# A change to a kernel

A Trainium2 kernel in Tile for eight cores. Each change is traced through the code before it is run; then its result is given, and at the end why.

## The inputs

From the reference program:

~~~python
kernel_name = 'mk_adaln_d1_jaxref_r8_61d2ea'
~~~

The reference program's inputs, by name, type and shape, before any split over the cores:

~~~text
L0_attn_x: bfloat16 [4, 512, 128]
L0_attn_Wd_q_w: bfloat16 [128, 64]
L0_attn_Wd_q_b: bfloat16 [64]
L0_attn_Wu_q_w: bfloat16 [64, 128]
L0_attn_Wu_q_b: bfloat16 [128]
L0_attn_Wq_r_w: bfloat16 [64, 128]
L0_attn_Wq_r_b: bfloat16 [128]
L0_attn_Wk_r_w: bfloat16 [128, 128]
L0_attn_Wk_r_b: bfloat16 [128]
L0_attn_Wd_kv_w: bfloat16 [128, 64]
L0_attn_Wd_kv_b: bfloat16 [64]
L0_attn_Wu_k_w: bfloat16 [64, 128]
L0_attn_Wu_k_b: bfloat16 [128]
L0_attn_Wu_v_w: bfloat16 [64, 128]
L0_attn_Wu_v_b: bfloat16 [128]
L0_attn_Wo_w: bfloat16 [128, 128]
L0_attn_Wo_b: bfloat16 [128]
L0_ffn_Wg: bfloat16 [128, 8]
L0_ffn_W1: bfloat16 [8, 128, 512]
L0_ffn_b1: bfloat16 [8, 512]
L0_ffn_W2: bfloat16 [8, 512, 128]
L0_ffn_b2: bfloat16 [8, 128]
L0_c: bfloat16 [4, 128]
L0_wmod: bfloat16 [128, 768]
~~~

## The kernel

This version passes the check below. Parts that the changes do not touch are left out, as marked.

~~~python
from contextlib import ExitStack
import numpy as np
import concourse.bass as bass
from concourse import mybir
F32, BF, F16, I32 = mybir.dt.float32, mybir.dt.bfloat16, mybir.dt.float16, mybir.dt.int32
ALU = mybir.AluOpType
ACT = mybir.ActivationFunctionType
AX = mybir.AxisListType
GROUP = [list(range(8))]
D, S, NQ, H, HD, E, FF = 128, 512, 256, 16, 8, 8, 512
TOPK = 512
NT = 64
SLACK = 0.125
SAFE = 80.0
BIAS_MM = {1, 4, 7, 10, 13}
WARM1, WARM2 = 9, 0
def input_shard_spec():
    return {"L0_attn_x": (("core_a", "core_b"), None, None), "L0_c": (("core_a", "core_b"), None)}
def _consts():
    import ml_dtypes
    p = np.arange(128)
    hb = (p[:, None] // 8 == p[None, :] // 8).astype(float)
    oz = np.zeros((128, 4, 32))
    for r in range(4):
        oz[:, r, 8 * r : 8 * r + 8] = 1
# ... lines 26 to 33 stand in the diff
    rope = np.stack([cs - 1, cs - 1, -sn, sn])
    rope = rope.astype(np.float32)
    rope = np.ascontiguousarray(rope.reshape(4, 2, 128, 2).transpose(0, 1, 3, 2)).reshape(4, S)
    sel = np.zeros((4, 32))
    sel[0, 0] = sel[1, 1] = sel[2, 0] = sel[3, 1] = 1
    iota = np.repeat(np.arange(1, NT + 1)[:, None], 16, 1).reshape(1, -1)
    iota = np.broadcast_to(iota, (128, NT * 16)).astype(ml_dtypes.bfloat16)
    return c16, c32, rope, sel.astype(np.float16), iota
def kernel(tc, ins, outs):
    nc = tc.nc
    pe, act, dve, pool, sp = nc.tensor, nc.scalar, nc.vector, nc.gpsimd, nc.sync
    A = {k[len("L0_") :]: v for k, v in ins.items()}
    out = outs[0]
    c16_h, c32_h, rope_h, sel_h, iota_h = _consts()
    c16_d = nc.inline_tensor(c16_h, name="k_c16")
    c32_d = nc.inline_tensor(c32_h, name="k_c32")
    rope_d = nc.inline_tensor(rope_h, name="k_rope")
    sel_d = nc.inline_tensor(sel_h, name="k_sel")
    iota_d = nc.inline_tensor(iota_h, name="k_iota")
    row = lambda ap: ap[:].rearrange("(o n) -> o n", o=1)
    with ExitStack() as es:
        sb = es.enter_context(tc.sbuf_pool(name="sb", bufs=1))
        def T(shape, dt, name):
# ... lines 57 to 85 stand in the diff
        sp.dma_start(out=wkr[:], in_=A["attn_Wk_r_w"][:, :])
        wq2 = T([64, 2, 128], BF, "wq2")
# ... lines 88 to 99 stand in the diff
        sp.dma_start(out=sel[:], in_=sel_d[:, :])
        wo = T([128, 128], BF, "wo")
        sp.dma_start(out=wo[:], in_=A["attn_Wo_w"][:, :])
        bo = T([1, 128], BF, "bo")
        sp.dma_start(out=bo[:], in_=row(A["attn_Wo_b"]))
        w1 = T([128, E, FF], BF, "w1")
        w2 = T([128, E, 4, 128], BF, "w2")
        for i in range(2):
            e = slice(4 * i, 4 * i + 4)
# ... lines 109 to 115 stand in the diff
        wg = T([128, E], BF, "wg")
        sp.dma_start(out=wg[:], in_=A["ffn_Wg"][:, :])
        b2 = T([E, 128], BF, "b2")
        sp.dma_start(out=b2[:], in_=A["ffn_b2"][:, :])
        iota = T([128, NT, 16], BF, "iota")
        sp.dma_start(out=iota[:].rearrange("p a b -> p (a b)"), in_=iota_d[:, :])
        pid_pe = nc.tensor.partition_id()
        off_pe = nc.tensor.snap((pid_pe % 2) * NQ)
        pid_pool = nc.gpsimd.partition_id()
        off_pool = nc.gpsimd.snap((pid_pool % 2) * NQ)
        nhalf_pool = nc.gpsimd.snap((pid_pool % 2) * 2)
        xof = T([128, 2, 128], F32, "xof")
        ones16 = T([128, 128], F16, "ones16")
        dve.memset(ones16[:], 1.0)
        eps = T([128, 1], F32, "eps")
        dve.memset(eps[:], 1e-5)
        onesb = T([128, 256], BF, "onesb")
        dve.memset(onesb[:], 1.0)
        brw = T([128, 3, 128], BF, "brw")
        dve.memset(brw[:, 0, :], 1.0078125 / TOPK / NT)
# ... lines 136 to 143 stand in the diff
        QM0 = T([32, NQ], F16, "QM0")
        modc = T([128, 4], F32, "modc")
        gab = T([128, 2, 128], F16, "gab")
        wog = T([128, 128], F16, "wog")
        bog = T([1, 128], F16, "bog")
# ... lines 149 to 164 stand in the diff
        ropeq = T([4, NQ], F32, "ropeq")
        scc = T([128, 128], F16, "scc")
        hT = T([128, S], F16, "hT")
# ... lines 168 to 177 stand in the diff
        first = set()
        def scores(g):
            us, sc = groups[g], SC(g)
            for t in range(2):
                for i, (h, half) in enumerate(us):
                    j, r = h // 4, h % 4
                    kt = 2 * half + t
# ... lines 185 to 217 stand in the diff
            agg(0)
            dve.bn_stats(st[:, 2, :], xt[:, 2, :])
            agg(1)
            dve.bn_stats(st[:, 3, :], xt[:, 3, :])
            agg(2)
            dve.tensor_copy(ccf[:], ccol[:])
            agg(3)
            dve.tensor_scalar(sce[:], sce[:], 1.0, None, ALU.add)
            lnv = T([128, 4], F32, "lnv")
            act.activation(lnv[:], mv[:, :, 1], ACT.Ln, bias=eps[:], scale=1.0)
# ... lines 228 to 361 stand in the diff
                dve.tensor_copy(gr[:], aux[:, 0:256])
                pool.tensor_scalar(gs[:], gr[:], 0.0, 2.0, ALU.is_ge, ALU.mult)
                pool.tensor_scalar(gs[:], gs[:], -1.0, None, ALU.add)
# ... lines 365 to 370 stand in the diff
                pool.tensor_tensor(wog[:], wo[:], gab[:, 0, :], ALU.mult)
                pool.tensor_tensor(bog[:], bof[:], gab[0:1, 0, :], ALU.mult)
            def fold_b1():
                pe.matmul(aux[:, 0:32], lhsT=b1r[:], rhs=ident[0:32, 0:32], start=True, stop=True, **MM)
                dve.tensor_copy(b1c[:], aux[:, 0:32])
            def fold_w2(e):
# ... lines 377 to 401 stand in the diff
                    qall = s3.tile([128, NQ], F16, name="qall")
                    dve.tensor_tensor(qall[:], QM[:, 0, :], QM[:, 1, :], ALU.add)
                    dve.tensor_tensor(qall[:], qall[:], QM[:, 2, :], ALU.add)
                    dve.tensor_tensor(qall[:], qall[:], QM[:, 3, :], ALU.add)
                    vt = s3.tile([128, 4, 128], F16, name="vt")
                    for n in range(4):
                        vzn = vz[:, n].rearrange("p h m -> p (h m)")
                        vzv = bass.AP(vzn.tensor, vzn.offset, [list(vzn.ap[0]), [128, 4], [40, 4], [1, 8]])
                        dve.tensor_copy(vt[:, n, :].rearrange("p (j r d) -> p j r d", j=4, r=4), vzv)
                    hcol = s3.tile([128, 1], F32, name="hcol")
                    mx = s3.tile([128, 2], F32, name="mx")
                    mh = s3.tile([128, 2, 128], BF, name="mh")
# ... lines 414 to 419 stand in the diff
                        for qt in range(2):
                            pe.matmul(sps, lhsT=qh[:, 128 * qt : 128 * qt + 128], rhs=KT[:], start=True, stop=True, **MM)
                            dve.reduce_max(mx[:, qt : qt + 1], sps, axis=AX.X)
                            dve.tensor_scalar(mh[:, qt, :], ident[:], mx[:, qt : qt + 1], -1.0, ALU.mult, ALU.mult)
                        for kt in range(4):
                            for qt in range(2):
                                q = slice(128 * qt, 128 * qt + 128)
                                pe.matmul(sc3[:, q], lhsT=KT[:, 128 * kt : 128 * kt + 128], rhs=qh[:, q], start=True, stop=False, **MM)
                                pe.matmul(sc3[:, q], lhsT=ones16[:], rhs=mh[:, qt, :], start=False, stop=True, **MM)
                            act.activation(pt3[:], sc3, ACT.Exp, scale=1.0 / 12)
                            pe.matmul(num3, lhsT=vt[:, kt, :], rhs=pt3[:], start=kt == 0, stop=kt == 3, **MM)
# ... lines 431 to 455 stand in the diff
            warm(WARM1)
        with tc.psum_pool(name="p4", bufs=1) as p4:
            HP = lambda shape, dt=F32: p4.tile(shape, dt, name="hp", bufs=3)
            MS = lambda shape: p4.tile(shape, F32, name="ms", bufs=1)
            ypb = [p4.tile([128, 512], F32, name=f"yp{i}") for i in range(4)]
            yp = lambda e, n: ypb[(0, 0, 1, 1, 2, 2, 3, 0)[e]][:, 256 * ((0, 1, 0, 1, 0, 1, 0, 0)[e]) + 128 * n : 256 * ((0, 1, 0, 1, 0, 1, 0, 0)[e]) + 128 * n + 128]
            st2 = T([128, 2, 6], F32, "st2")
            mv2 = T([128, 2, 2], F32, "mv2")
            for n in range(2):
                dve.bn_stats(st2[:, n, :], x1[:, n, :])
            for n in range(2):
                dve.bn_aggr(mv2[:, n, :], st2[:, n, :])
            ln2 = T([128, 2], F32, "ln2")
            act.activation(ln2[:], mv2[:, :, 1], ACT.Ln, bias=eps[:], scale=1.0)
            rs2 = T([128, 2], F32, "rs2")
            act.activation(rs2[:], ln2[:], ACT.Exp, scale=-0.5)
            xn2 = T([128, 2, 128], F16, "xn2")
            h2 = T([128, NQ], F16, "h2")
            wm = MS([128, 256])
            warm(WARM2, wm)
            h2p = [HP([128, 128]) for _ in range(2)]
            lgp = HP([128, 2, E])
            for n in range(2):
                dve.tensor_scalar(xn2[:, n, :], x1[:, n, :], mv2[:, n, 0:1], rs2[:, n : n + 1], ALU.subtract, ALU.mult)
                pe.matmul(h2p[n][:], lhsT=xn2[:, n, :], rhs=ident[:], start=True, stop=True, **MM)
            warm(2, wm)
            for n in range(2):
                q = slice(128 * n, 128 * n + 128)
                dve.tensor_scalar(h2[:, q], h2p[n][:], modc[:, 3:4], modc[:, 2:3], ALU.mult, ALU.add)
                pe.matmul(lgp[:, n, :], lhsT=h2[:, q], rhs=wg[:], start=True, stop=True, **MM)
            lg = T([128, E, 2], F32, "lg")
            dve.tensor_copy(lg[:], lgp[:].rearrange("p n e -> p e n"))
            lx = T([128, 8, 2], F32, "lx")
            with tc.collective(replica_groups=GROUP, shared_outs=[lx[:]], sems=1) as cc:
                (recv,) = cc.sems
                cc.remote_dma_broadcast_einops(lx[:], lg[:], remote_sem=recv, rearrange="R p S n -> S p R n")
                cc.wait_inc(recv, 16, acquire=[lx[:]])
            gt = T([128, E, 2], F32, "gt")
            mk = T([128, 8, 2], F32, "mk")
            msk = T([128, 8, 2], F32, "msk")
            rr = [T([128, 16], F32, f"rr{i}") for i in range(3)]
            db = [T([128, 16], BF, f"db{i}") for i in range(3)]
            nn = [T([128, 1], F32, f"nn{i}") for i in range(3)]
            lxf = lx[:].rearrange("p r n -> p (r n)")
            def bracket():
                pn = T([128, 2], BF, "pn")
                scrap = T([128, 16], F32, "scrap")
                dve.tensor_scalar(scrap[:], lxf, 1e-20, 0.0, ALU.max, ALU.add, accum_out=pn[:, 0:1])
                dve.tensor_scalar(scrap[:], lxf, 0.0, 0.0, ALU.min, ALU.add, accum_out=pn[:, 1:2])
                br = MS([128, 2])
                pe.matmul(br[:, 0:1], lhsT=brw[:, 0, :], rhs=pn[:, 0:1], start=True, stop=False, **MM)
                pe.matmul(br[:, 0:1], lhsT=brw[:, 1, :], rhs=pn[:, 1:2], start=False, stop=True, **MM)
                pe.matmul(br[:, 1:2], lhsT=brw[:, 2, :], rhs=pn[:, 1:2], start=True, stop=True, **MM)
                rw = T([128, 1], F32, "rw")
                dve.reciprocal(rw[:], br[:, 0:1])
                dve.tensor_scalar(rr[0][:], lxf, br[:, 1:2], rw[:], ALU.subtract, ALU.mult)
                dve.tensor_scalar(db[0][:], rr[0][:], -1.0, float(NT), ALU.max, ALU.min)
            def search(it):
                ind = T([128, NT, 16], BF, "ind")
                dve.tensor_tensor(ind[:], db[it][:].unsqueeze(1).to_broadcast([128, NT, 16]), iota[:], ALU.is_ge)
                cnt = MS([128, NT])
                for v in range(16):
                    pe.matmul(cnt[:], lhsT=ones16[:], rhs=ind[:, :, v], start=(v == 0), stop=(v == 15), **MM)
                junk = T([128, NT], F32, "junk")
                off = -SLACK if it < 2 else 0.0
                dve.tensor_scalar(junk[:], cnt[:], float(TOPK) - 0.5, off, ALU.is_ge, ALU.add, accum_out=nn[it][:])
                if it < 2:
                    s = NT / (1.0 + SLACK)
                    dve.tensor_scalar(db[it + 1][:], rr[it][:], nn[it][:], s, ALU.subtract, ALU.mult)
                else:
                    dve.tensor_scalar(msk[:].rearrange("p r n -> p (r n)"), db[2][:], nn[2][:], None, ALU.is_ge)
            def refine(it):
                s = NT / (1.0 + SLACK)
                dve.tensor_scalar(rr[it + 1][:], rr[it][:], nn[it][:], s, ALU.subtract, ALU.mult)
            def gate_act():
                act.activation(gt[:], lg[:], ACT.Tanh, scale=0.5)
            def gate_dve():
                dve.tensor_scalar(gt[:], gt[:], 0.5, 0.5, ALU.mult, ALU.add)
            hids = {}
            def w1mm(k):
                e, c2 = k // 2, k % 2
                if c2 == 0:
                    hids[e] = hpool.tile([128, 4, NQ], BF, name="hid")
                hp = HP([128, 2, NQ])
                bm = k in BIAS_MM
                for t in range(2):
                    c = 2 * c2 + t
                    if bm:
                        pe.matmul(hp[:, t, :], lhsT=b1w[:, e, 128 * c : 128 * c + 128], rhs=onesb[:], start=True, stop=False, **MM)
# ... lines 545 to 547 left out
                else:
                    for t in range(2):
                        c = 2 * c2 + t
                        act.activation(hids[e][:, c, :], hp[:, t, :], ACT.Gelu, bias=b1c[:, 4 * e + c : 4 * e + c + 1])
# ... lines 552 to 556 left out
            ob = T([128, 2, 128], BF, "ob")
            wt = T([128, E, 2], F32, "wt")
            wt16 = T([128, 2, E], F16, "wt16")
            wtT = T([E, NQ], F16, "wtT")
            def exchange():
                with tc.collective(replica_groups=GROUP, shared_outs=[mk[:]], sems=1) as cc:
                    (recv,) = cc.sems
                    cc.remote_dma_broadcast_einops(mk[:], msk[:], remote_sem=recv, rearrange="R p S n -> S p R n")
                    cc.wait_inc(recv, 16, acquire=[mk[:]])
                dve.tensor_tensor(wt[:], mk[:], gt[:], ALU.mult)
                dve.tensor_copy(wt16[:], wt[:].rearrange("p e n -> p n e"))
            def combine(e):
                for n in range(2):
                    dve.scalar_tensor_tensor(ob[:, n, :] if e == E - 1 else acc[:, n, :], yp(e, n), wt[:, e, n : n + 1], x1[:, n, :] if e == 0 else acc[:, n, :], ALU.mult, ALU.add)
            def bias2():
                bp = MS([128, 512])
                for n in range(2):
                    pe.matmul(bp[0:E, 256 + 128 * n : 384 + 128 * n], lhsT=wt16[:, n, :], rhs=ident[:], start=True, stop=True, **MM)
                dve.tensor_copy(wtT[:], bp[0:E, 256:512])
                for n in range(2):
                    pe.matmul(bp[:, 128 * n : 128 * n + 128], lhsT=wtT[:, 128 * n : 128 * n + 128], rhs=b2g[:], start=True, stop=True, **MM)
                dve.tensor_tensor(acc[:].rearrange("p n d -> p (n d)"), acc[:].rearrange("p n d -> p (n d)"), bp[:, 0:256], ALU.add)
            hpool = es.enter_context(tc.sbuf_pool(name="hp", bufs=3))
# ... lines 580 to 594 left out
            og = T([128, 8, 256], BF, "og")
            with tc.collective(replica_groups=GROUP, shared_outs=[og[:]], sems=1) as cc:
                (recv,) = cc.sems
                cc.remote_dma_broadcast_einops(og[:], ob[:].rearrange("p n d -> p (n d)"), remote_sem=recv, repeat="R p f -> S p R f")
                cc.wait_inc(recv, 16, acquire=[og[:]])
            sp.dma_start(out=out[:, :, :].rearrange("b s d -> (b s) d").rearrange("(r p n) d -> p r (n d)", p=128, n=2), in_=og[:])
        region.close()
~~~

## The check

Each version is built for the chip and then run in the instruction-level simulator with its race detector on. The run must end, and the outputs must be finite and agree with the reference within bounds. A version can fail by a data race, a semaphore race, a deadlock, NaN or inf, wrong values, a read of memory that it has not written, or a refusal by the build. The simulator fills memory that was never written with NaN and refuses most reads of bytes that still belong to an earlier tile. Tile gives a tile its slot at its first write; tiles of one tag take their slots in the order in which the code first writes them, while other ready work may be reordered; a deadlock over slots is found when the kernel is built. The race detector takes semaphore waits and drains, with what follows from them, as order. Queue order serves between TensorE's matmuls and transposes, except in the row-tile case below; on another engine it does not order a compute instruction's write after an earlier compute instruction's read, whatever the distance. It also counts as data races, when nothing orders them, two engines on one PSUM bank and 32-partition quadrant, reads included; two matmuls from different row tiles of one tiling mode into one bank and quadrant; and two Pool instructions in which different Q7 cores both read or both write the same 16 partitions, the cores being counted from each operand's start partition. A wait on an engine's compute instruction covers its earlier compute instructions. Most reads of SBUF or PSUM bytes last written under another tensor's name are refused, padding included.

## Change 1, to the kernel above

~~~diff
--- before.py
+++ after.py
@@ -26,8 +26,7 @@
     c16 = np.concatenate([hb, oz.reshape(128, 128)], 1).astype(np.float16)
     rmask = ((p[:, None] // 8) % 4 == np.arange(4)[None]).astype(np.float32)
     hmask = (p[:, None] // 8 == np.arange(16)[None]).astype(np.float32)
-    h0 = (p[:, None] < 8).astype(np.float32)
-    c32 = np.concatenate([rmask, h0, hmask], 1).astype(np.float32)
+    c32 = np.concatenate([rmask, hmask], 1).astype(np.float32)
     pos = np.arange(S, dtype=np.float32)
     ang = pos * np.float32(1.0 / 64)
     cs, sn = np.cos(ang), np.sin(ang)
@@ -57,29 +56,29 @@
             return sb.tile(shape, dt, name=name)
         region = ExitStack()
         region.enter_context(tc.manual_schedule())
-        act.preload_act_table_set("natural_log_exp_and_others")
         col = lambda ap: ap[:].rearrange("(n o) -> n o", o=1)
         xt = T([128, 4, 128], BF, "xt")
         sp.dma_start(out=xt[:].rearrange("p (h n) d -> p h n d", h=2), in_=A["attn_x"][0].rearrange("(h p n) d -> p h n d", p=128, n=2))
+        wmod = T([128, 768], BF, "wmod")
+        act.dma_start(out=wmod[:], in_=A["wmod"][:, :])
+        act.preload_act_table_set("natural_log_exp_and_others")
         ident = T([128, 128], F16, "ident")
         pool.memset(ident[:], 0.0)
         pool.affine_select(out=ident[:], in_=ident[:], pattern=[[-1, 128]], compare_op=ALU.not_equal, fill=1.0, base=0, channel_multiplier=1)
         b1w = T([128, E, FF], BF, "b1w")
-        pool.memset(b1w[:], 0.0)
         ccol = T([128, 1], BF, "ccol")
         bdc = T([128, 1], BF, "bdc")
-        bcol = T([128, 5], BF, "bcol")
+        bcol = T([128, 4], BF, "bcol")
         with nc.allow_non_contiguous_dma(reason="single columns"):
             sp.dma_start(out=ccol[:], in_=A["c"][:, :].rearrange("o d -> d o"))
-            pool.dma_start(out=bdc[64:128, :], in_=col(A["attn_Wd_kv_b"]))
             pool.dma_start(out=bdc[0:64, :], in_=col(A["attn_Wd_q_b"]))
-            for i, k in enumerate(("Wk_r_b", "Wu_k_b", "Wq_r_b", "Wu_q_b", "Wu_v_b")):
+            for i, k in enumerate(("Wq_r_b", "Wu_q_b", "Wu_v_b", "Wk_r_b")):
                 pool.dma_start(out=bcol[:, i : i + 1], in_=col(A["attn_" + k]))
+                if i == 1:
+                    pool.dma_start(out=bdc[64:128, :], in_=col(A["attn_Wd_kv_b"]))
         wd = T([128, 128], BF, "wd")
         sp.dma_start(out=wd[:, 0:64], in_=A["attn_Wd_q_w"][:, :])
         sp.dma_start(out=wd[:, 64:128], in_=A["attn_Wd_kv_w"][:, :])
-        wmod = T([128, 768], BF, "wmod")
-        sp.dma_start(out=wmod[:], in_=A["wmod"][:, :])
         wkv = T([128, 2, 128], BF, "wkv")
         sp.dma_start(out=wkv[64:128, 0, :], in_=A["attn_Wu_k_w"][:, :])
         wkr = T([128, 128], BF, "wkr")
@@ -88,12 +87,12 @@
         sp.dma_start(out=wq2[:, 0, :], in_=A["attn_Wq_r_w"][:, :])
         sp.dma_start(out=wq2[:, 1, :], in_=A["attn_Wu_q_w"][:, :])
         sp.dma_start(out=wkv[64:128, 1, :], in_=A["attn_Wu_v_w"][:, :])
+        c32 = T([128, 20], F32, "c32")
+        sp.dma_start(out=c32[:], in_=c32_d[:, :])
+        rmask, hmask = c32[:, 0:4], c32[:, 4:20]
         c16 = T([128, 256], F16, "c16")
         sp.dma_start(out=c16[:], in_=c16_d[:, :])
         hb, oz = c16[:, 0:128], c16[:, 128:256]
-        c32 = T([128, 21], F32, "c32")
-        sp.dma_start(out=c32[:], in_=c32_d[:, :])
-        rmask, h0m, hmask = c32[:, 0:4], c32[:, 4:5], c32[:, 5:21]
         rope = T([4, S], F32, "rope")
         sp.dma_start(out=rope[:], in_=rope_d[:, :])
         sel = T([4, 32], F16, "sel")
@@ -109,7 +108,6 @@
             sp.dma_start(out=w2[:, e], in_=A["ffn_W2"][e].rearrange("e (c p) h -> p e c h", p=128))
         b1r = T([32, 128], BF, "b1r")
         sp.dma_start(out=b1r[:], in_=A["ffn_b1"][:, :].rearrange("e (c f) -> (e c) f", f=128))
-        sp.dma_start(out=b1w[0:1], in_=A["ffn_b1"][:, :].rearrange("e (o f) -> o e f", o=1))
         for i in range(2):
             e = slice(4 * i, 4 * i + 4)
             sp.dma_start(out=w1[:, e, :], in_=A["ffn_W1"][e].rearrange("e d f -> d e f"))
@@ -136,8 +134,6 @@
         dve.memset(brw[:, 1, :], -1.359375 / 2048 / NT)
         dve.memset(brw[:, 2, :], 1.359375 / 2048)
         vz = T([128, 4, H, 32], F16, "vz")
-        slow = T([128, NQ], F16, "slow")
-        dve.memset(slow[:], 0.0)
         KT = T([128, S], F16, "KT")
         QM = T([128, 4, NQ], F16, "QM")
         KT0 = T([32, S], F16, "KT0")
@@ -149,16 +145,12 @@
         b2g = T([E, 128], F16, "b2g")
         w2g = T([128, E, 4, 128], F16, "w2g")
         b1c = T([128, 32], F32, "b1c")
-        scl = T([128, 1], F32, "scl")
-        scl0 = T([128, 1], F32, "scl0")
-        okc = T([128, 1], F32, "okc")
         flag = T([1, 1], I32, "flag")
         attnT = T([128, NQ], F16, "attnT")
         MM = dict(skip_group_check=True)
-        bkq = T([128, 2], F32, "bkq")
+        bq = T([128, 1], F32, "bq")
         bvc = T([128, 1], F16, "bvc")
-        zbs = T([128, 2], F16, "zbs")
-        cnt0 = T([128, 1], F32, "cnt0")
+        zbs = T([128, 1], F16, "zbs")
         sa16 = T([128, 1], F16, "sa16")
         zk = T([128, 4], F16, "zk")
         z4 = T([128, 4], F16, "z4")
@@ -168,10 +160,15 @@
         wkc = T([128, 128], F16, "wkc")
         wqc = T([128, 132], F16, "wqc")
         wvc = T([128, 128], F16, "wvc")
+        sq = T([128, S + NQ], BF, "sq")
+        qf = T([128, NQ], F16, "qf")
         attn = ExitStack()
         pA = attn.enter_context(tc.psum_pool(name="pA", bufs=1))
+        nd = pA.tile([128, 512], F32, name="nd")
+        aux = pA.tile([128, 512], F32, name="aux")
+        num, den = nd[:, 0:NQ], nd[:, NQ : 2 * NQ]
         pools = {}
-        ppool = attn.enter_context(tc.sbuf_pool(name="pp", bufs=3))
+        ppool = attn.enter_context(tc.sbuf_pool(name="pp", bufs=5))
         SC = lambda g: (pools["p1"] if g % 2 else pA).tile([128, 1536], F32, name="sc")
         units = [(4 * j + r, half) for r in (1, 2, 3, 0) for half in range(2) for j in (1, 2, 3, 0)]
         groups = [units[i : i + 3] for i in range(0, len(units), 3)]
@@ -185,33 +182,41 @@
                     kk, qq = (KT[32 * j : 32 * j + 32], QM[32 * j : 32 * j + 32, r, :]) if h else (KT0, QM0[:])
                     pe.matmul(sc[:, 512 * i + 256 * t : 512 * i + 256 * t + 256], lhsT=kk[:, 128 * kt : 128 * kt + 128], rhs=qq, start=True, stop=True, tile_position=(32 * j, 0), **MM)
             return sc
+        pts, pss = {}, {}
         def exps(g, sc):
             w = 512 * len(groups[g])
             pt = ppool.tile([128, 1536], BF, name="pt")
-            act.activation(pt[:, 0:w], sc[:, 0:w], ACT.Exp, scale=scl[:] if g < 9 else scl0[:])
-            return pt
-        def values(us, pt, ps):
+            act.activation(pt[:, 0:w], sc[:, 0:w], ACT.Exp, scale=1.0 / 12)
+            pts[g] = pt
+        def sums(g):
+            n = len(groups[g])
+            ps = ppool.tile([128, 3, NQ], BF, name="ps")
+            pv = pts[g][:, 0 : 512 * n].rearrange("p (i t q) -> p i t q", i=n, t=2)
+            dve.tensor_tensor(ps[:, 0:n, :], pv[:, :, 0, :], pv[:, :, 1, :], ALU.add)
+            pss[g] = ps
+        def values(b):
             for k, which in ((0, 0), (1, 0), (0, 1)):
-                for i, (h, half) in enumerate(us):
+                for u in range(4 * b, 4 * b + 4):
+                    (h, half), (g, i) = units[u], divmod(u, 3)
                     j, r = h // 4, h % 4
                     kt = 2 * half + k
                     st_ = j not in first
                     first.add(j)
-                    lhsT, rhs, dst = (vz[:, kt, h, :], pt[:, 512 * i + 256 * k : 512 * i + 256 * k + 256], pools["nd"][:, 0:NQ]) if which == 0 else (oz[:, 32 * r : 32 * r + 32], ps[:, i, :], pools["nd"][:, NQ:])
-                    pe.matmul(dst[32 * j : 32 * j + 32, :], lhsT=lhsT, rhs=rhs, start=st_, stop=r == 0 and half == 1, tile_position=(0, 32 * j), **MM)
+                    lhsT, rhs, dst = (vz[:, kt, h, :], pts[g][:, 512 * i + 256 * k : 512 * i + 256 * k + 256], num) if which == 0 else (oz[:, 32 * r : 32 * r + 32], pss[g][:, i, :], den)
+                    pe.matmul(dst[32 * j : 32 * j + 32, :], lhsT=lhsT, rhs=rhs, start=st_, stop=b == 7, tile_position=(0, 32 * j), **MM)
         with tc.psum_pool(name="p0", bufs=1) as p0:
-            B = [p0.tile([128, 512], F32, name=f"B{i}") for i in range(5)]
-            wdp, wqp, vp = B[0][:, 0:128], B[0][:, 128:260], B[0]
-            wcp, modp, bkp, bvp, badp = B[1][:, 0:256], B[1][:, 256:260], B[1][:, 260:261], B[1][:, 261:262], B[1][:, 262:263]
-            bqp, zbp, nkp = B[2][:, 0:1], B[2][:, 4:6], B[2]
-            htp = [B[4][:, 0:256], B[3][:, 0:256]]
-            ktp, qtp, nqp = B[3], B[4][:, 0:256], B[4][:, 256:512]
+            B = [p0.tile([128, 512], F32, name=f"B{i}") for i in range(3)]
+            wdp, wqp, wkp, wvp = B[0][:, 0:128], B[0][:, 256:388], aux[:, 256:384], B[2][:, 256:384]
+            modp, bqp, zbp, bvp = B[1][:, 0:4], B[1][:, 8:9], B[1][:, 9:10], B[2][:, 384:385]
+            htp = [nd[:, 0:256], B[2][:, 0:256]]
+            ktp, qtp, vp = [B[2][:, 0:256], nd[:, 0:256]], aux[:, 0:256], aux
             sce = T([128, 1], F32, "sce")
             act.activation(sce[:], ccol[:], ACT.Exp, scale=-1.0)
             st = T([128, 4, 6], F32, "st")
             mv = T([128, 4, 2], F32, "mv")
             scr = T([128, 1], F32, "scr")
             ccf = T([128, 1], F32, "ccf")
+            sc1 = T([128, 1], F16, "sc1")
             agg = lambda n: dve.bn_aggr(mv[:, n, :], st[:, n, :])
             dve.bn_stats(st[:, 0, :], xt[:, 0, :])
             dve.bn_stats(st[:, 1, :], xt[:, 1, :])
@@ -228,134 +233,117 @@
             rs = T([128, 4], F32, "rs")
             act.activation(rs[:], lnv[:], ACT.Exp, scale=-0.5)
             dve.reciprocal(scr[:], sce[:])
-            dve.tensor_scalar(scc[:], ones16[:], ccf[:], scr[:], ALU.mult, ALU.mult)
+            dve.tensor_scalar(sc1[:], ccf[:], scr[:], None, ALU.mult)
             xn = T([128, 4, 128], F16, "xn")
             def norm(n):
                 dve.tensor_scalar(xn[:, n, :], xt[:, n, :], mv[:, n, 0:1], rs[:, n : n + 1], ALU.subtract, ALU.mult)
                 pe.matmul(htp[n // 2][:, 128 * (n % 2) : 128 * (n % 2) + 128], lhsT=xn[:, n, :], rhs=ident[:], start=True, stop=True, **MM)
+            pe.matmul(wdp, lhsT=wd[:], rhs=ident[:], start=True, stop=True, **MM)
             for i, j in enumerate((0, 1, 3, 4)):
-                pe.matmul(modp[:, i : i + 1], lhsT=wmod[:, 128 * j : 128 * j + 128], rhs=scc[:, 0:1], start=True, stop=True, **MM)
-            pe.matmul(wdp, lhsT=wd[:], rhs=ident[:], start=True, stop=True, **MM)
+                pe.matmul(modp[:, i : i + 1], lhsT=wmod[:, 128 * j : 128 * j + 128], rhs=sc1[:], start=True, stop=i % 2 == 0, **MM)
+                if i % 2:
+                    pe.matmul(modp[:, i : i + 1], lhsT=ident[:], rhs=ones16[:, 0:1], start=False, stop=True, **MM)
             wdT = T([128, 128], F16, "wdT")
             act.activation(wdT[:], wdp, ACT.Copy)
             norm(2)
             norm(3)
             dve.tensor_copy(modc[:], modp)
-            pe.matmul(wcp[:, 0:128], lhsT=wdT[64:128, :], rhs=wkv[64:128, 0, :], start=True, stop=True, **MM)
+            pe.matmul(wkp, lhsT=wdT[64:128, :], rhs=wkv[64:128, 0, :], start=True, stop=False, **MM)
+            pe.matmul(wkp, lhsT=ident[:], rhs=wkr[:], start=False, stop=True, **MM)
             norm(0)
-            dve.tensor_scalar(modc[:, 1:4:2], modc[:, 1:4:2], 1.0, None, ALU.add)
+            for i in range(2):
+                pe.matmul(wqp[:, 0:128], lhsT=wdT[0:64, :], rhs=wq2[:, i, :], start=i == 0, stop=i == 1, **MM)
+            for o, c in ((128, slice(0, 2)), (130, slice(1, 2)), (131, slice(0, 1))):
+                pe.matmul(wqp[:, o : o + c.stop - c.start], lhsT=wdT[0:64, :], rhs=wq2[:, 0, c], start=True, stop=True, **MM)
             norm(1)
             act.activation(hT[:, 256:512], htp[1], ACT.Copy, scale=modc[:, 1:2])
-            dve.tensor_tensor(wkc[:], wcp[:, 0:128], wkr[:], ALU.add)
+            act.activation(wkc[:], wkp, ACT.Copy)
+            act.activation(wqc[:], wqp, ACT.Copy)
+            dve.tensor_copy(sa16[:], modc[:, 0:1])
             dve.tensor_scalar(hT[:, 0:256], htp[0], modc[:, 1:2], None, ALU.mult)
-            dve.tensor_copy(sa16[:], modc[:, 0:1])
-            for i, w in enumerate((wq2[:, 0, :], wq2[:, 1, :])):
-                pe.matmul(wqp[:, 0:128], lhsT=wdT[0:64, :], rhs=w, start=i == 0, stop=i == 1, **MM)
-            for o, c in ((128, slice(0, 2)), (130, slice(1, 2)), (131, slice(0, 1))):
-                pe.matmul(wqp[:, o : o + c.stop - c.start], lhsT=wdT[0:64, :], rhs=wq2[:, 0, c], start=True, stop=True, **MM)
-            act.activation(wqc[:], wqp, ACT.Copy)
+            pool.memset(vz[:], 0.0)
             pool.tensor_copy(xof[:], xt[:, bass.ds(nhalf_pool, 2), :])
             for z, w in ((zk, wkr), (z4, ident)):
                 pool.tensor_copy(z[:, 0:2], w[:, 0:2])
                 pool.tensor_copy(z[:, 2:3], w[:, 1:2])
                 pool.tensor_copy(z[:, 3:4], w[:, 0:1])
-            bcf = T([128, 5], F32, "bcf")
-            pool.tensor_copy(bcf[:], bcol[:])
-            pool.memset(vz[:], 0.0)
             pool.tensor_copy(ropeq[:], rope[:, bass.ds(off_pool, NQ)])
-            sq = T([128, S + NQ], BF, "sq")
-            qf = T([128, NQ], F16, "qf")
-            pe.matmul(bkp, lhsT=wkv[64:128, 0, :], rhs=bdc[64:128, :], start=True, stop=False, **MM)
-            pe.matmul(bkp, lhsT=wkc[:], rhs=sa16[:], start=False, stop=True, **MM)
-            pe.matmul(ktp[:], lhsT=wkc[:], rhs=hT[:], start=True, stop=True, **MM)
-            dve.scalar_tensor_tensor(bkq[:, 0:1], bkp, bcf[:, 0:1], bcf[:, 1:2], ALU.add, ALU.add)
-            pe.matmul(qtp, lhsT=wqc[:, 0:128], rhs=hT[:, bass.ds(off_pe, NQ)], start=True, stop=True, **MM)
-            pe.matmul(bqp, lhsT=wq2[:, 0, :], rhs=bdc[0:64, :], start=True, stop=False, **MM)
-            pe.matmul(bqp, lhsT=wq2[:, 1, :], rhs=bdc[0:64, :], start=False, stop=False, **MM)
-            pe.matmul(bqp, lhsT=wqc[:, 0:128], rhs=sa16[:], start=False, stop=True, **MM)
-            pe.matmul(zbp[:, 0:1], lhsT=wq2[:, 0, :], rhs=bdc[0:64, :], start=True, stop=True, **MM)
-            dve.scalar_tensor_tensor(bkq[:, 1:2], bqp, bcf[:, 2:3], bcf[:, 3:4], ALU.add, ALU.add)
-            act.activation(sq[:, 0:S], ktp[:], ACT.Square, bias=bkq[:, 0:1])
-            dve.tensor_scalar(qf[:], qtp, bkq[:, 1:2], None, ALU.add)
-            act.activation(sq[:, S:], qf[:], ACT.Square)
-            pe.matmul(wcp[:, 128:256], lhsT=wdT[64:128, :], rhs=wkv[64:128, 1, :], start=True, stop=True, **MM)
-            dve.tensor_tensor(zbs[:, 0:1], zbp[:, 0:1], bcf[:, 2:3], ALU.add)
-            dve.tensor_scalar(QM[:, 1, :], qf[:], rmask[:, 1:2], None, ALU.mult)
+            qown = hT[:, bass.ds(off_pe, NQ)]
+            pe.matmul(ktp[1], lhsT=wkc[:], rhs=hT[:, 256:512], start=True, stop=True, **MM)
+            pe.matmul(bqp, lhsT=wqc[:, 0:128], rhs=sa16[:], start=True, stop=False, **MM)
+            for i in range(2):
+                pe.matmul(bqp, lhsT=wq2[:, i, :], rhs=bdc[0:64, :], start=False, stop=False, **MM)
+            for i in range(2):
+                pe.matmul(bqp, lhsT=ident[:], rhs=bcol[:, i : i + 1], start=False, stop=i == 1, **MM)
+            pe.matmul(ktp[0], lhsT=wkc[:], rhs=hT[:, 0:256], start=True, stop=True, **MM)
+            pe.matmul(qtp, lhsT=wqc[:, 0:128], rhs=qown, start=True, stop=True, **MM)
+            dve.tensor_copy(bq[:], bqp)
+            act.activation(KT[:, 0:256], ktp[0], ACT.Copy)
+            act.activation(KT[:, 256:512], ktp[1], ACT.Copy)
+            dve.tensor_scalar(QM[:, 1, :], qtp, bq[:], rmask[:, 1:2], ALU.add, ALU.mult)
+            sc0 = scores(0)
+            exps(0, sc0)
+            dve.tensor_scalar(qf[:], qtp, bq[:], None, ALU.add)
             for r in (2, 3, 0):
                 pool.tensor_scalar(QM[:, r, :], qf[:], rmask[:, r : r + 1], None, ALU.mult)
-            dve.tensor_scalar(KT[:], ktp[:], bkq[:, 0:1], None, ALU.add)
-            pe.matmul(nkp[:], lhsT=hb, rhs=sq[:, 0:S], start=True, stop=True, **MM)
-            pe.matmul(nqp, lhsT=hb, rhs=sq[:, S:], start=True, stop=True, **MM)
-            sc0 = scores(0)
-            nm = T([128, 2], F32, "nm")
-            dve.reduce_max(nm[:, 0:1], nkp[:], axis=AX.X)
-            dve.reduce_max(nm[:, 1:2], nqp, axis=AX.X)
-            bad = T([128, 1], BF, "bad")
-            dve.tensor_scalar(bad[:], nm[:, 0:1], nm[:, 1:2], float((12 * SAFE) ** 2), ALU.mult, ALU.is_ge)
-            act.activation(wvc[:], wcp[:, 128:256], ACT.Copy)
-            pe.matmul(badp, lhsT=ones16[:], rhs=bad[:], start=True, stop=True, **MM)
-            dve.tensor_scalar(scl[:], badp, 0.5, 1.0 / 12, ALU.is_lt, ALU.mult)
-            dve.tensor_copy(cnt0[:], badp)
+            pe.matmul(wvp, lhsT=wdT[64:128, :], rhs=wkv[64:128, 1, :], start=True, stop=True, **MM)
+            pe.matmul(zbp, lhsT=wq2[:, 0, :], rhs=bdc[0:64, :], start=True, stop=False, **MM)
+            pe.matmul(zbp, lhsT=ident[:], rhs=bcol[:, 0:1], start=False, stop=True, **MM)
+            dve.tensor_copy(wvc[:], wvp)
+            pe.matmul(bvp, lhsT=wkv[64:128, 1, :], rhs=bdc[64:128, :], start=True, stop=False, **MM)
+            pe.matmul(bvp, lhsT=ident[:], rhs=bcol[:, 2:3], start=False, stop=False, **MM)
+            pe.matmul(bvp, lhsT=wvc[:], rhs=sa16[:], start=False, stop=True, **MM)
+            dve.tensor_copy(zbs[:], zbp)
+            dve.tensor_copy(bvc[:], bvp)
             for n in range(4):
                 pe.matmul(vp[:, 128 * n : 128 * n + 128], lhsT=hT[:, 128 * n : 128 * n + 128], rhs=wvc[:], start=True, stop=True, **MM)
-            pt0 = exps(0, sc0)
-            pe.matmul(bvp, lhsT=wkv[64:128, 1, :], rhs=bdc[64:128, :], start=True, stop=False, **MM)
-            pe.matmul(bvp, lhsT=wvc[:], rhs=sa16[:], start=False, stop=True, **MM)
             for n in range(4):
                 vzn = vz[:, n].rearrange("p h m -> p (h m)")
                 vzv = bass.AP(vzn.tensor, vzn.offset, [list(vzn.ap[0]), [128, 4], [40, 4], [1, 8]])
                 dve.tensor_copy(vzv, vp[:, 128 * n : 128 * n + 128].rearrange("p (j r d) -> p j r d", j=4, r=4))
-            dve.tensor_tensor(bvc[:], bvp, bcf[:, 4:5], ALU.add)
-            dve.tensor_copy(zbs[:, 1:2], bcf[:, 0:1])
+            dve.tensor_scalar(scc[:], ones16[:], ccf[:], scr[:], ALU.mult, ALU.mult)
         with attn, tc.psum_pool(name="p1", bufs=1) as p1:
             pools["p1"] = p1
-            nd = p1.tile([128, 512], F32, name="nd")
-            aux = p1.tile([128, 512], F32, name="aux")
-            num, den = nd[:, 0:NQ], nd[:, NQ : 2 * NQ]
-            pools["nd"] = nd
             zt = T([4, S + NQ], F16, "zt")
             zb = T([4, 2], F32, "zb")
-            sq0 = T([32, S + NQ], BF, "sq0")
-            nm0 = T([32, 2], F32, "nm0")
-            bad0 = T([32, 1], BF, "bad0")
+            nm = T([128, 2], F32, "nm")
+            bad = T([128, 1], BF, "bad")
             bof = T([1, 128], F32, "bof")
             gm = T([128, 256], F32, "gm")
             gs = T([128, 256], F32, "gs")
             gr = T([128, 256], F32, "gr")
-            qown = hT[:, bass.ds(off_pe, NQ)]
             def rope_zk():
-                for i, w in enumerate((wqc[:, 128:132], zk[:])):
-                    pe.matmul(aux[0:4, 510 + i : 511 + i], lhsT=z4[:], rhs=zbs[:, i : i + 1], start=True, stop=False, **MM)
-                    pe.matmul(aux[0:4, 510 + i : 511 + i], lhsT=w, rhs=sa16[:], start=False, stop=True, **MM)
-                dve.tensor_copy(zb[:], aux[0:4, 510:512])
+                for i, (w, z) in enumerate(((wqc[:, 128:132], zbs[:]), (zk[:], bcol[:, 3:4]))):
+                    pe.matmul(nd[0:4, i : i + 1], lhsT=z4[:], rhs=z, start=True, stop=False, **MM)
+                    pe.matmul(nd[0:4, i : i + 1], lhsT=w, rhs=sa16[:], start=False, stop=True, **MM)
                 pe.matmul(aux[0:4, :], lhsT=zk[:], rhs=hT[:], start=True, stop=True, **MM)
+                dve.tensor_copy(zb[:], nd[0:4, 0:2])
                 dve.scalar_tensor_tensor(zt[:, 0:S], aux[0:4, :], zb[:, 1:2], rope[:], ALU.add, ALU.mult)
             def rope_zq():
                 pe.matmul(aux[0:4, 0:NQ], lhsT=wqc[:, 128:132], rhs=qown, start=True, stop=True, **MM)
                 dve.scalar_tensor_tensor(zt[:, S:], aux[0:4, 0:NQ], zb[:, 0:1], ropeq[:], ALU.add, ALU.mult)
             def rope_k():
-                pe.matmul(aux[0:32, :], lhsT=wkc[:, 0:32], rhs=hT[:], start=True, stop=False, **MM)
-                pe.matmul(aux[0:32, :], lhsT=sel[:], rhs=zt[:, 0:S], start=False, stop=True, **MM)
-                dve.tensor_scalar(KT0[:], aux[0:32, :], bkq[0:32, 0:1], None, ALU.add)
-                pool.tensor_tensor(sq0[:, 0:S], KT0[:], KT0[:], ALU.mult)
+                pe.matmul(aux[0:32, :], lhsT=sel[:], rhs=zt[:, 0:S], start=True, stop=True, **MM)
+                dve.tensor_tensor(KT0[:], aux[0:32, :], KT[0:32, :], ALU.add)
             def rope_q():
-                pe.matmul(aux[0:32, 0:NQ], lhsT=wqc[:, 0:32], rhs=qown, start=True, stop=False, **MM)
-                pe.matmul(aux[0:32, 0:NQ], lhsT=sel[:], rhs=zt[:, S:], start=False, stop=True, **MM)
-                dve.tensor_scalar(QM0[:], aux[0:32, 0:NQ], bkq[0:32, 1:2], h0m[0:32], ALU.add, ALU.mult)
-                pool.tensor_tensor(sq0[:, S:], QM0[:], QM0[:], ALU.mult)
-            def rope_nk():
-                pe.matmul(aux[0:32, :], lhsT=hb[0:32, 0:32], rhs=sq0[:, 0:S], start=True, stop=True, **MM)
-                dve.reduce_max(nm0[:, 0:1], aux[0:32, :], axis=AX.X)
-            def rope_nq():
-                pe.matmul(aux[0:32, 0:NQ], lhsT=hb[0:32, 0:32], rhs=sq0[:, S:], start=True, stop=True, **MM)
-                dve.reduce_max(nm0[:, 1:2], aux[0:32, 0:NQ], axis=AX.X)
-                dve.tensor_scalar(bad0[:], nm0[:, 0:1], nm0[:, 1:2], float((12 * SAFE) ** 2), ALU.mult, ALU.is_ge)
-            def guard0():
-                pe.matmul(aux[:, 0:1], lhsT=ones16[0:32, :], rhs=bad0[:], start=True, stop=True, **MM)
-                dve.tensor_tensor(cnt0[:], cnt0[:], aux[:, 0:1], ALU.add)
-                dve.tensor_scalar(okc[:], cnt0[:], 0.5, None, ALU.is_lt)
-                dve.tensor_scalar(scl0[:], okc[:], 1.0 / 12, None, ALU.mult)
-                dve.tensor_copy(flag[:], cnt0[0:1, :])
+                pe.matmul(aux[0:32, 0:NQ], lhsT=sel[:], rhs=zt[:, S:], start=True, stop=True, **MM)
+                dve.tensor_tensor(QM0[:], aux[0:32, 0:NQ], QM[0:32, 0, :], ALU.add)
+            def squares():
+                pool.tensor_tensor(sq[:, 0:S], KT[:], KT[:], ALU.mult)
+                pool.tensor_tensor(sq[:, S:], qf[:], qf[:], ALU.mult)
+            def squares0():
+                pool.tensor_tensor(sq[0:8, 0:S], KT0[0:8, :], KT0[0:8, :], ALU.mult)
+                pool.tensor_tensor(sq[0:8, S:], QM0[0:8, :], QM0[0:8, :], ALU.mult)
+            def norm_k():
+                pe.matmul(aux[:], lhsT=hb, rhs=sq[:, 0:S], start=True, stop=True, **MM)
+                dve.reduce_max(nm[:, 0:1], aux[:], axis=AX.X)
+            def norm_q():
+                pe.matmul(aux[:, 0:NQ], lhsT=hb, rhs=sq[:, S:], start=True, stop=True, **MM)
+                dve.reduce_max(nm[:, 1:2], aux[:, 0:NQ], axis=AX.X)
+                dve.tensor_scalar(bad[:], nm[:, 0:1], nm[:, 1:2], float((12 * SAFE) ** 2), ALU.mult, ALU.is_ge)
+            def guard():
+                pe.matmul(aux[:, 0:1], lhsT=ones16[:], rhs=bad[:], start=True, stop=True, **MM)
+                dve.tensor_copy(flag[:], aux[0:1, 0:1])
             def gates():
                 for i, j in enumerate((2, 5)):
                     pe.matmul(aux[:, 128 * i : 128 * i + 128], lhsT=scc[:], rhs=wmod[:, 128 * j : 128 * j + 128], start=True, stop=True, **MM)
@@ -365,6 +353,9 @@
                 pool.tensor_tensor(gm[:], gs[:], gr[:], ALU.mult)
                 pool.tensor_scalar(gm[:], gm[:], 0.25, None, ALU.max)
                 pool.tensor_tensor(gab[:].rearrange("p a b -> p (a b)"), gs[:], gm[:], ALU.mult)
+            def zero_b1():
+                pool.memset(b1w[:], 0.0)
+                sp.dma_start(out=b1w[0:1], in_=A["ffn_b1"][:, :].rearrange("e (o f) -> o e f", o=1))
             def fold_o():
                 pe.matmul(aux[0:1, 0:128], lhsT=bvc[:], rhs=wo[:], start=True, stop=True, **MM)
                 dve.tensor_tensor(bof[:], aux[0:1, 0:128], bo[:], ALU.add)
@@ -377,25 +368,41 @@
                 pool.tensor_tensor(w2g[:, e], w2[:, e], gab[:, 1:2, :].to_broadcast([128, 4, 128]), ALU.mult)
             def fold_b2():
                 pool.tensor_tensor(b2g[:], b2[:], gab[0:E, 1, :], ALU.mult)
-            extra = [[rope_zk], [gates, rope_zq], [rope_k], [rope_q], [rope_nk], [rope_nq], [guard0], [fold_b1], [fold_o], [fold_b2], []]
-            for e in range(E):
-                extra[e + 2].append(lambda e=e: fold_w2(e))
+            w2f = [lambda e=e: fold_w2(e) for e in range(E)]
+            extra = [[], [rope_zk, squares], [gates, zero_b1], [rope_zq], [rope_k, w2f[0]], [rope_q, squares0, w2f[1]], [norm_k, w2f[2]], [norm_q], [guard, fold_b1, w2f[3]], [fold_o, fold_b2, w2f[4]], [w2f[5], w2f[6], w2f[7]]]
+            after = {2: 0, 3: 1, 4: 2, 6: 3, 7: 4, 8: 5, 10: 6}
             scs = [sc0, scores(1)]
             for g, us in enumerate(groups):
-                pt = pt0 if g == 0 else exps(g, scs[g])
+                if g:
+                    exps(g, scs[g])
+                if g in after:
+                    values(after[g])
+                for f in extra[g]:
+                    f()
                 if g + 2 < len(groups):
                     scs.append(scores(g + 2))
-                n = len(us)
-                ps = ppool.tile([128, 3, NQ], BF, name="ps")
-                pv = pt[:, 0 : 512 * n].rearrange("p (i t q) -> p i t q", i=n, t=2)
-                dve.tensor_tensor(ps[:, 0:n, :], pv[:, :, 0, :], pv[:, :, 1, :], ALU.add)
-                values(us, pt, ps)
-                for f in extra[g]:
-                    f()
+                sums(g)
+            values(7)
+            dum = SC(0)
+            def warm(n, dst=dum):
+                for _ in range(n):
+                    pe.matmul(dst[:, 0:256], lhsT=ident[:], rhs=hT[:, 0:256], start=True, stop=True, **MM)
+            x1p = aux[:, 0:NQ]
+            for n in range(2):
+                pe.matmul(x1p[:, 128 * n : 128 * n + 128], lhsT=onesb[0:1, 0:128], rhs=bog[:], start=n == 0, stop=False, **MM)
+            warm(4)
+            dens = T([128, NQ], F32, "dens")
+            for n in range(2):
+                q = slice(128 * n, 128 * n + 128)
+                act.activation(dens[:, q], den[:, q], ACT.Ln)
+            for n in range(2):
+                q = slice(128 * n, 128 * n + 128)
+                act.activation(dens[:, q], dens[:, q], ACT.Exp, scale=-1.0)
+                dve.tensor_tensor(attnT[:, q], num[:, q], dens[:, q], ALU.mult)
             fl = nc.values_load(flag[0:1, 0:1], min_val=0, max_val=256)
             with tc.If(fl > 0):
                 with tc.sbuf_pool(name="sp3", bufs=1) as s3:
-                    ps = SC(0)
+                    ps = SC(1)
                     sps, sc3, num3, den3 = ps[:, 0:512], ps[:, 512:768], ps[:, 1024:1280], ps[:, 1280:1536]
                     dve.tensor_copy(KT[0:8, :], KT0[0:8, :])
                     dve.tensor_copy(QM[0:32, 0, :], QM0[:])
@@ -414,6 +421,7 @@
                     qh = s3.tile([128, NQ], F16, name="qh")
                     pt3 = s3.tile([128, NQ], BF, name="pt3")
                     rd3 = s3.tile([128, NQ], F32, name="rd3")
+                    dve.memset(attnT[:], 0.0)
                     with tc.For_i(0, H, 1) as h:
                         dve.tensor_copy(hcol[:], hmask[:, bass.ds(h, 1)])
                         dve.tensor_scalar(qh[:], qall[:], hcol[:], None, ALU.mult)
@@ -431,25 +439,9 @@
                             pe.matmul(den3, lhsT=ones16[:], rhs=pt3[:], start=False, stop=kt == 3, **MM)
                         dve.reciprocal(rd3[:], den3)
                         dve.scalar_tensor_tensor(rd3[:], num3, hcol[:], rd3[:], ALU.mult, ALU.mult)
-                        dve.tensor_tensor(slow[:], slow[:], rd3[:], ALU.add)
-            dum = SC(0)
-            def warm(n, dst=dum):
-                for _ in range(n):
-                    pe.matmul(dst[:, 0:256], lhsT=ident[:], rhs=hT[:, 0:256], start=True, stop=True, **MM)
-            x1p = aux[:, 0:NQ]
-            for n in range(2):
-                pe.matmul(x1p[:, 128 * n : 128 * n + 128], lhsT=onesb[0:1, 0:128], rhs=bog[:], start=n == 0, stop=False, **MM)
-            for n in range(2):
-                pe.matmul(x1p[:, 128 * n : 128 * n + 128], lhsT=slow[:, 128 * n : 128 * n + 128], rhs=wog[:], start=False, stop=False, **MM)
-            warm(4)
-            dens = T([128, NQ], F32, "dens")
+                        dve.tensor_tensor(attnT[:], attnT[:], rd3[:], ALU.add)
             for n in range(2):
                 q = slice(128 * n, 128 * n + 128)
-                act.activation(dens[:, q], den[:, q], ACT.Ln)
-            for n in range(2):
-                q = slice(128 * n, 128 * n + 128)
-                act.activation(dens[:, q], dens[:, q], ACT.Exp, scale=-1.0)
-                dve.scalar_tensor_tensor(attnT[:, q], num[:, q], okc[:], dens[:, q], ALU.mult, ALU.mult)
                 pe.matmul(x1p[:, q], lhsT=attnT[:, q], rhs=wog[:], start=False, stop=True, **MM)
             x1 = T([128, 2, 128], F32, "x1")
             dve.tensor_tensor(x1[:].rearrange("p n d -> p (n d)"), x1p, xof[:].rearrange("p n d -> p (n d)"), ALU.add)
~~~

### Trace

1. Hunks in order.
- Constants: `c32` loses `h0`, so it is 20 wide.
- Loads: `wmod` moves to the ACT queue, the `b1w` memset and DMA move later, and `bcol` is reordered to 4 columns.
- Tiles: `slow`, `scl`, `scl0`, `okc`, `cnt0` and `bkq` go; `bq` and `sc1` come.
- PSUM: `nd` and `aux` move to pA, p0 shrinks to 3 banks, and `ppool` goes to `bufs=5`.
- `exps`, `sums` and `values(b)` are split.
- Projections: the K bias is dropped and biases are added through the PE.
- The normalisation moves before the `If`, and the slow path writes `attnT`.

2. PSUM banks. pA holds `sc` (1536 fp32, 3 banks), `nd` 1 and `aux` 1, which is 5. p0 adds `B0..B2`, giving 8. After p0 closes, p1 holds only `sc`, 3 banks, again 8. The pools still close in stack order. It fits exactly.

3. SBUF. `pt` is 3072 B and `ps` 1536 B, so two more buffers cost 9216 B, while `slow` and `sq0` give back about 2 KiB. The large printed tiles (`b1w`, `w1`, `w2`, `w2g` at 8 KiB each) leave the total far below the limit.

4. Does `values(b)` find its `pts` and `pss`? 32 units make 11 groups, the last of 2. `values(0)` at g=2 needs units 0-3, groups 0 and 1; `sums(1)` ran at g=1. `values(3)` at g=6 needs 12-15, groups 4 and 5. `values(6)` at g=10 needs 24-27, groups 8 and 9. `values(7)` after the loop needs groups 9 and 10. All are present.

5. Slot deadlock with 5 buffers? `pt(5)` reuses `pt(0)`, whose last reader is `values(0)` at g=2. `pt(6)` needs `pt(1)`, finished by `values(1)` at g=3. `pt(9)` needs `pt(4)`, units 12-14, read by `values(3)` at g=6. `pt(10)` needs `pt(5)`, units 15-17, finished by `values(4)` at g=7. `ps(10)` comes later still. Every release precedes its reuse in program order, so no cycle forms.

6. Accumulation in `nd`. Each block of four units covers j = 1, 2, 3, 0, so `values(0)` sets `start` once per quadrant, on `num`. The PSUM page says that clears the bits over the whole bank on that quadrant, so the first `den` matmul overwrites. The earlier uses of `nd` (`htp[0]`, `ktp[1]`, the `zb` columns at g=1) are done before g=2. `rope_zk` writes `nd[0:4, 0:2]`, and the `zb` copy precedes `values(0)` in program order, which Tile turns into a wait. This closes.

7. Row tiles. In p0, `aux` gets `wkp` from rows 64-127 (K=64), then K=128 work. `B[0]` gets `wqp` from rows 0-63 only. `B[1]` has `bqp` and `zbp`, both from rows 0-63 or full height. `B[2]` has `wvp` and `bvp`, both from rows 64-127 or full. No bank mixes the two 64-row tiles. In `scores`, each bank i holds one unit, hence one j, and reuse waits on `exps`. No conflict.

8. Aliases in p0. `ktp[1]` takes `nd` after `dve.tensor_scalar(hT[:, 0:256], htp[0], ...)`. `ktp[0]` takes `B[2]` after the ACT copy of `htp[1]`; both inputs are exactly those reads' results. `qtp` takes `aux` after `wkc` was read, and `vp` after `qf`. Each reader shares its tile with the next writer, which Tile tracks per bank.

9. Is dropping K's bias right? It adds q·b, equal for all keys, so softmax is unchanged. For the rope head, `KT0 = KT + sel·zt` with `zt = (zk·h + zb)·rope` gives R(k+b) − b, again constant over keys. `zb[:,1]` uses `bcol[:, 3:4]`, now `Wk_r_b`; `bq` uses columns 0 and 1, the two q biases; `bvp` uses column 2, `Wu_v_b`. The indices agree.

10. `QM0` lost the `h0m` mask. `QM[0:32, 0, :]` is masked by `rmask[:, 0]`, which on partitions 0-31 keeps only 0-7, and `sel` has entries only in columns 0 and 1. The mask is implied.

11. The modulation. `modc[:, 1]` and `[:, 3]` get +1 through `ident @ ones16` for i=1 and 3. Each column's group finishes before the next `start`, so cleared bits cost nothing. `sc1` is ccf·scr, the old column of `scc`; `scc` itself is written at the end of p0, before `gates`.

12. First reads. `QM` r=2 is first read by `scores(2)` (unit 8), written on Pool beforehand. `KT0` and `QM0` are first read by `squares0`, right after `rope_q` at g=5, and then by `scores(9)` (unit 27), issued at g=7; they are written at g=4 and g=5. `squares0` overwrites `sq[0:8]` after `squares`, both Pool outputs starting at partition 0, so core 0 owns both writes; `norm_k` at g=6 follows. `b1w` is zeroed at g=2 and then row 0 is loaded, long before `w1mm`. `gab` exists from g=2 before `fold_w2(0)` at g=4; all eight experts appear.

13. Operand rules. `KT0` is one PSUM input plus one SBUF input at partition 0. `QM[:, 1]` uses two fp32 pointer scalars. Pool touches only SBUF in the new lines. fp16 against bf16 matmuls already stood in `wmod` against `scc`. Nothing illegal appears.

14. The tail. `dum = SC(0)` waits for `exps(10)` in pA, while the slow path takes `SC(1)` in p1, freed by `exps(9)`, so the live `dum` cannot block it. `x1p` starts with the `bog` rows, and n=1 finds clear bits; after the `If`, `attnT` accumulates. Could ACT's `den` read meet DVE's `num` read in bank `nd`? DVE waits on the Exp into `dens`, which follows both Ln reads on ACT, so the reads are ordered.

15. Slow path. `flag` is 0 unless the norm product trips the limit; if it trips, `dve.memset(attnT[:], 0.0)` discards the fast result. `hmask` is `c32[:, 4:20]`, matching the new layout. Removed names (`okc`, `slow`, `bcf`, `bkq`) have no printed use left; lines left out cannot be checked.

16. Weighing. No fault was found. The riskiest new access is the shared `nd` bank across `htp`, `ktp[1]`, `zb` and num/den, closed by the per-quadrant `start` in `values(0)` and by the reads that precede each reuse. The forecast is a pass.

Verdict before the run: it passes the check (chance of passing: 79 in 100).

### Result

The version passed the check.

## Why change 1 passed

A near version failed with a data race:

~~~text
concourse.bass_interp.WorkerRaceCondition: Worker process crashed during simulation: 1 (exit code 1), 2 (exit code 1), 3 (exit code 1), 4 (exit code 1), 5 (exit code 1), 6 (exit code 1), 7 (exit code 1), 8 (exit code 1)
[cut]
~~~

From that version to this one:

~~~diff
--- before.py
+++ after.py
@@ -207,6 +207,6 @@
         with tc.psum_pool(name="p0", bufs=1) as p0:
             B = [p0.tile([128, 512], F32, name=f"B{i}") for i in range(3)]
-            wdp, wvp, wkp, wqp = B[0][:, 0:128], B[0][:, 0:128], B[0][:, 128:256], B[0][:, 256:388]
-            modp, bqp, zbp, bvp = B[1][:, 0:4], B[1][:, 8:9], B[1][:, 9:10], B[1][:, 10:11]
+            wdp, wqp, wkp, wvp = B[0][:, 0:128], B[0][:, 256:388], aux[:, 256:384], B[2][:, 256:384]
+            modp, bqp, zbp, bvp = B[1][:, 0:4], B[1][:, 8:9], B[1][:, 9:10], B[2][:, 384:385]
             htp = [nd[:, 0:256], B[2][:, 0:256]]
             ktp, qtp, vp = [B[2][:, 0:256], nd[:, 0:256]], aux[:, 0:256], aux
~~~

The place most easily broken was the sharing of PSUM banks by the 64-row matmuls. `wdT[64:128, :]` and `wkv[64:128, ...]` use one row tile; `wdT[0:64, :]`, `wq2` and `bdc[0:64, :]` use the other. By the stated check, queue order does not serve between TensorE instructions from different row tiles of one tiling mode in one bank and quadrant. The Trainium skill's PSUM page gives the hazard itself, measured as error 1004 or silently wrong sums.

The near version put `wkp`, `wvp` and `wqp` all in `B[0]`, and `bqp`, `zbp` and `bvp` all in `B[1]`, so both banks mixed the two row tiles. Its message as printed, `WorkerRaceCondition` on workers 1 to 8, does not name the pair. In the printed order no wait that covers the earlier matmuls stands between `wkp` and `wqp`, nor between `zbp` and `bvp`. The other pairs are ordered: before `wvp` TensorE has waited for `wqc`, which is read from `wqp`, and before `bvp` it has waited for `QM[:, 1, :]`, which follows the read of `bqp`.

The passing lines put `wkp` in `aux[:, 256:384]`, `wvp` in `B[2][:, 256:384]` and `bvp` in `B[2][:, 384:385]`. `B[0]` and `B[1]` keep 64-row writes from rows 0-63, while `aux` and `B[2]` have them from rows 64-127. The other p0 matmuls in these banks contract over all 128 rows. Which pair alone would trip the detector was not run.

On a chip. No chip run of this version is shown, and a pass in the simulator leaves that open.

The trace in hindsight. The forecast was right. Step 7 decided it: "No bank mixes the two 64-row tiles" holds on recount. One step is false. Step 8 says of `ktp[1]` and `ktp[0]` that "both inputs are exactly those reads' results". They are crossed: `ktp[1]` overwrites `nd`, read by the DVE write of `hT[:, 0:256]`, but its rhs is `hT[:, 256:512]`; `ktp[0]` overwrites `B[2]`, read by ACT, with rhs `hT[:, 0:256]`. Tile's dependency on the shared bank orders them, as that step's last sentence says. The group, slot and byte counts of steps 3 to 5 recount correctly. Step 3's total rests on left-out tiles and step 15's removed names on left-out lines; the pass settles both for the build.

To carry over. When a change repacks PSUM tiles, list for each bank and quadrant the start row and contraction height of every matmul, and check that 64-row matmuls of one tiling mode from rows 0-63 and from rows 64-127 never share one without a wait that covers the earlier matmul or an explicit drain.
